# A change to a kernel

A Trainium2 kernel in raw Bass. Each change is traced through the code before it is run; then its result is given, and at the end why.

## The inputs

From the reference program:

~~~python
kernel_name = 'mk_vit_tower_d1_tok_img512_r4_b5b8f3'
~~~

The reference program's inputs, by name, type and shape:

~~~text
x: float32 [64, 112, 112, 3]
L0_tok_conv_w: float32 [16, 16, 15, 128]
L0_tok_conv_b: float32 [128]
L0_tok_gamma: float32 [128]
L0_tok_beta: float32 [128]
L0_tok_dense_w: float32 [128, 128]
L0_tok_dense_b: float32 [128]
L0_attn_gamma: float32 [128]
L0_attn_w_qkv: float32 [128, 1536]
L0_attn_w_out: float32 [512, 128]
L0_ffn_Wg: float32 [128, 8]
L0_ffn_W1: float32 [8, 128, 512]
L0_ffn_b1: float32 [8, 512]
L0_ffn_W2: float32 [8, 512, 128]
L0_ffn_b2: float32 [8, 128]
~~~

## The kernel

This version passes the check below. Parts that the changes do not touch are left out, as marked.

~~~python
from contextlib import ExitStack
import numpy as np
import concourse.bass as bass
from concourse import mybir
F32 = mybir.dt.float32
F32R = mybir.dt.float32r
F16 = mybir.dt.float16
ALU = mybir.AluOpType
ACT = mybir.ActivationFunctionType
AX_X = mybir.AxisListType.X
D = 128
N = 49
IMAGES = 64
GROUPS = 8
GI = IMAGES // GROUPS
T = GI * N
TOKENS = IMAGES * N
PATCH, SIDE, CH = 16, 7, 3
K_CONV = 960
KC = 8
KP = K_CONV // KC
PARTS = 4
PC = KC // PARTS
PAIRS = 4
HD = 64
QT = T // 4
EXPERTS, DFF = 8, 512
FC = EXPERTS * DFF // D
W1_PART = EXPERTS * DFF // GROUPS
TAB = 64
LOG_SCALE = 2.0 ** 20
RMS_FLOOR = (1e-8 ** 2 / D) * 1e-5
C_IDENT, C_CENTRE, C_HEADS, C_HEADROWS, C_NEGID, C_COS, C_SIN = 0, 128, 256, 384, 512, 561, 610
C_WIDTH = C_SIN + 49
V_CONVB, V_GAMMA, V_BETA, V_DENSEB, V_ATTNG, V_B1, V_B2 = 0, 1, 2, 3, 4, 5, 37
V_WIDTH = 45
def vit_tower(nc, patches, shifted_w, vectors, dense_w, w_qkv, w_out, w_gate, w1, w2, consts, out):
    with ExitStack() as ctx:
        def sem(name):
            return ctx.enter_context(nc.semaphore(name))
        def sb(name, shape, dt=F32, scope=ctx):
            return scope.enter_context(nc.sbuf_tensor(name, shape, dt))
        psum = ctx.enter_context(nc.psum_tensor("psum", [128, 8, 512], F32))
# ... lines 44 to 69 left out
        with ExitStack() as own:
# ... lines 71 to 128 left out
            def _(sp):
                for c in range(PARTS):
                    sp.dma_start(shifts[:, c, :, :], shifted_w[:, c, :, :]).then_inc(shifts_in[c], 16)
                    sp.dma_start(patch[:, PC * c:PC * c + PC, :], patches[0, :, PC * c:PC * c + PC, :]).then_inc(patch_in[c], 16)
                sp.dma_start(qkv_raw, w_qkv).then_inc(qkv_in, 16)
                def next_patches(g):
                    for c in range(PARTS):
                        sp.wait_ge(conv_done, (g - 1) * (PARTS) + c + 1)
                        sp.dma_start(patch[:, PC * c:PC * c + PC, :],
                                     patches[bass.ds(g, 1), :, PC * c:PC * c + PC, :].rearrange("a p c t -> p (a c) t")).then_inc(patch_in[c], 16)
                next_patches(1)
                sp.dma_start(w1_raw, w1).then_inc(ffn_in, 16)
                with sp.Fori(2, GROUPS) as g:
                    next_patches(g)
            @block.scalar
            def _(act):
                act.preload_act_table_set("natural_log_exp_and_others")
                act.dma_start(vec[:, :], vectors).then_inc(small_in, 16)
                act.dma_start(const[:, :], consts).then_inc(small_in, 16)
                act.dma_start(dense_raw[:, :], dense_w).then_inc(small_in, 16)
                act.dma_start(wo_sb[:, :, :], w_out).then_inc(attn_in, 16)
                act.dma_start(wg_sb[:, :], w_gate).then_inc(attn_in, 16)
                def leave_conv(g):
                    act.wait_ge(conv_done, (g + 1) * (PARTS))
                    if not (isinstance(g, int) and g == 0):
                        act.wait_ge(var1_done, g)
                    nc.scalar.activation(square[:, :], Y, ACT.Square, bias=conv_bc[:, 0:1]).then_inc(y_out, 1)
                    if not (isinstance(g, int) and g == 0):
                        act.wait_ge(y_normed_done, g)
                    nc.scalar.activation(y[:, :], Y, ACT.Identity, bias=conv_bc[:, 0:1]).then_inc(y_out, 1)
                def norm1(g):
                    act.wait_ge(var1_done, g + 1)
                    nc.scalar.activation(log1[:, :], VAR1, ACT.Ln, bias=eps_conv).then_inc(log1_done, 1)
                    act.wait_ge(log1_done, g + 1)
                    nc.scalar.activation(rstd1[:, :], log1[:, :], ACT.Exp, scale=-0.5).then_inc(rstd1_done, 1)
                def leave_dense(g):
                    act.wait_ge(dense_done, 2 * g + 1)
                    nc.scalar.activation(square2[:, :], CENTRED, ACT.Square, bias=dense_bc[:, 0:1]).then_inc(square2_done, 1)
                    act.wait_ge(dense_done, 2 * g + 2)
                    nc.scalar.activation(residual[:, bass.ds(g * T, T)], PLAIN, ACT.Identity, bias=dense_b[:, 0:1]).then_inc(residual_done, 1)
                def norm2(g):
                    act.wait_ge(floored_done, g + 1)
                    nc.scalar.activation(log2[:, :], floored[:, :], ACT.Ln, scale=LOG_SCALE).then_inc(log2_done, 1)
                    act.wait_ge(log2_done, g + 1)
                    if not (isinstance(g, int) and g == 0):
                        act.wait_ge(normed_done, g)
                    nc.scalar.activation(rstd2[:, :], log2[:, :], ACT.Exp, scale=-0.5, bias=ln_shift).then_inc(rstd2_done, 1)
                def split_w1(i):
                    here = bass.ds(i * W1_PART, W1_PART)
                    nc.scalar.activation(w1_hi[:, here], w1_raw[:, here], ACT.Copy).then_inc(w1_hi_done, 1)
                act.wait_ge(bias_ready, 3)
                leave_conv(0)
                norm1(0)
                act.wait_ge(qkv_steps, 1)
                nc.scalar.activation(wqk_hi[:, 0, :], qkv_raw[:, 0:8 * D], ACT.Copy).then_inc(qkv_hi_done, 1)
                nc.scalar.activation(wv_hi[:, :], qkv_raw[:, 8 * D:12 * D], ACT.Copy).then_inc(qkv_hi_done, 1)
                leave_conv(1)
                leave_dense(0)
                act.wait_ge(ffn_in, 16)
                split_w1(0)
                with act.Fori(2, GROUPS) as g:
                    norm2(g - 2)
                    norm1(g - 1)
                    split_w1(g - 1)
                    leave_conv(g)
                    leave_dense(g - 1)
                norm2(GROUPS - 2)
                norm1(GROUPS - 1)
                split_w1(GROUPS - 1)
                leave_dense(GROUPS - 1)
                norm2(GROUPS - 1)
# ... lines 200 to 240 left out
                def scale1(g):
                    dve.wait_ge(rstd1_done, g + 1)
                    dve.wait_ge(y_out, 2 * g + 2)
                    if not (isinstance(g, int) and g == 0):
                        dve.wait_ge(dense_done, 2 * g)
                    nc.vector.tensor_tensor(y_normed[:, :], y[:, :], rstd1[:, :], ALU.mult).then_inc(y_normed_done, 1)
# ... lines 247 to 269 left out
            def _(pool):
                for t in (k_hi, k_lo, *v_hi, *v_lo):
                    nc.gpsimd.memset(t[:, :, :, :].bitcast(F32), 0.0).then_inc(kv_fill, 1)
                pool.wait_ge(qkv_in, 16)
                pool.wait_ge(small_in, 48)
                nc.gpsimd.tensor_scalar(qkv_raw, qkv_raw, vec[:, V_ATTNG:V_ATTNG + 1], None, ALU.mult).then_inc(qkv_steps, 1)
                pool.wait_ge(qkv_hi_done, 2)
                nc.gpsimd.tensor_tensor(wv_lo[:, :], qkv_raw[:, 8 * D:12 * D], wv_hi[:, :].bitcast(F32), ALU.subtract).then_inc(qkv_steps, 1)
                nc.gpsimd.tensor_tensor(wqk_lo[:, 0, :], qkv_raw[:, 0:8 * D], wqk_hi[:, 0, :].bitcast(F32), ALU.subtract).then_inc(qkv_steps, 1)
                with pool.Fori(0, GROUPS) as i:
                    pool.wait_ge(w1_hi_done, i + 1)
                    here = bass.ds(i * W1_PART, W1_PART)
                    nc.gpsimd.tensor_tensor(w1_lo[:, here], w1_raw[:, here], w1_hi[:, here].bitcast(F32), ALU.subtract).then_inc(qkv_steps, 1)
            @block.tensor
            def _(pe):
                def conv(g, first, last):
                    if first == 0 and not (isinstance(g, int) and g == 0):
                        pe.wait_ge(y_out, 2 * g)
                    for c in range(first, last):
                        if c % PC == 0:
                            pe.wait_ge(patch_in[c // PC], 16 * g + 16)
                            if isinstance(g, int) and g == 0:
                                pe.wait_ge(conv_ready, c // PC + 1)
                        mm = pe.matmul(Y, conv_w[:, c, :], patch[:, c, :], start=(c == 0), stop=(c == KC - 1))
                        if c % PC == PC - 1:
                            mm.then_inc(conv_done, 1)
                def variance1(g):
                    pe.wait_ge(y_out, 2 * g + 1)
                    if not (isinstance(g, int) and g == 0):
                        pe.wait_ge(log1_done, g)
                    pe.matmul(VAR1, ones_mean[:, :], square[:, :], start=True, stop=True).then_inc(var1_done, 1)
                def dense(g):
                    pe.wait_ge(y_normed_done, g + 1)
                    if not (isinstance(g, int) and g == 0):
                        pe.wait_ge(normed_done, g)
                    pe.matmul(CENTRED, dense_c[:, :], y_normed[:, :], start=True, stop=True).then_inc(dense_done, 1)
                    if not (isinstance(g, int) and g == 0):
                        pe.wait_ge(residual_done, g)
                    pe.matmul(PLAIN, dense_g[:, :], y_normed[:, :], start=True, stop=True).then_inc(dense_done, 1)
                def variance2(g):
                    pe.wait_ge(square2_done, g + 1)
                    if not (isinstance(g, int) and g == 0):
                        pe.wait_ge(floored_done, g)
                    pe.matmul(VAR2, ones_mean[:, :], square2[:, :], start=True, stop=True).then_inc(var2_done, 1)
                conv(0, 0, KC)
                pe.wait_ge(dense_ready, 1)
                pe.matmul(BIAS[:, 0:1], centre, vec[:, V_CONVB:V_CONVB + 1], start=True, stop=True)
                pe.matmul(BIAS[:, 1:2], dense_raw[:, :], vec[:, V_BETA:V_BETA + 1], start=True, stop=True).then_inc(bias_mm, 1)
                pe.wait_ge(bias_ready, 2)
                pe.matmul(BIAS[:, 2:3], centre, dense_b[:, :], start=True, stop=True).then_inc(bias_mm, 1)
                pe.wait_ge(fills, 5)
                conv(1, 0, 3)
                variance1(0)
                conv(1, 3, KC)
                dense(0)
                with pe.Fori(2, GROUPS) as g:
                    conv(g, 0, 1)
                    variance2(g - 2)
                    conv(g, 1, 3)
                    variance1(g - 1)
                    conv(g, 3, KC)
                    dense(g - 1)
                variance2(GROUPS - 2)
                variance1(GROUPS - 1)
                dense(GROUPS - 1)
                variance2(GROUPS - 1)
        with ExitStack() as own:
# ... lines 337 to 402 left out
            WIDE = N + 1
            BANK_QK, BANK_SCORES, BANK_V = (RING, RING + 1), RING + 2, RING + 2
            K, Q = 0, 1
            V_ITEMS = GROUPS * GI // 2
            def images(tile, width=N):
                return tile[:, 0:GI * width].rearrange("p (b n) -> p b n", b=GI)
            def before(g, j, back):
                return (g, j - back) if j >= back else (g - 1, j - back + PAIRS)
            def v_item(g, j, odd):
                return (g, j + 1, odd) if j < 3 else (g + 1, 0, 1 - odd)
            def known(g):
                return isinstance(g, int)
            def exists(pair_or_group):
                g = pair_or_group[0] if isinstance(pair_or_group, tuple) else pair_or_group
                return not known(g) or 0 <= g < GROUPS
            LAST = GROUPS - 1
            def out_bank(g):
                return RING + 1 if known(g) and g == LAST else X0
            def spread_bank(g, i):
                if known(g) and g >= LAST - 1:
                    return ((RING, RING + 2), (LG, OUT))[g - (LAST - 1)][i]
                return X0
            FIRST, PAST = 3, GROUPS - 1
# ... lines 426 to 438 left out
            def _(pe):
                def project(g, j, odd, side):
                    n = PAIRS * g + j
                    if j == 0 and side == K:
                        pe.wait_ge(x_lo_done, g + 1)
                    for swapped in range(2):
                        if side == Q:
                            pe.wait_ge(term_done[swapped], n + 1)
                        elif not (known(g) and n == 0):
                            pe.wait_ge(term_done[2 + swapped], n)
                        at = ((1 - side) * PAIRS + j) * D
                        hi, lo = wqk_hi[:, swapped, at:at + D], wqk_lo[:, swapped, at:at + D]
                        to = images(psum[:, BANK_QK[swapped], :], WIDE)
                        pe.matmul(to, hi, x_hi[odd][:, :, 0:WIDE], start=True, stop=False)
                        pe.matmul(to, hi, x_lo[odd][:, :, 0:WIDE], start=False, stop=False)
                        pe.matmul(to, lo, x_hi[odd][:, :, 0:WIDE], start=False, stop=True).then_inc(proj_done, 1)
                def values(g, p, odd):
                    pe.wait_ge(x_lo_done, g + 1)
# ... lines 457 to 466 left out
                    pe.matmul(to, lo, wv_hi[:, :], start=False, stop=False)
                    pe.matmul(to, hi, wv_lo[:, :], start=False, stop=True).then_inc(values_done, 1)
                def scores(g, j):
                    n = PAIRS * g + j
                    pe.wait_ge(qk_hi_done, 3 * n + 3)
                    pe.wait_ge(v_lo_done, min(n + 3, V_ITEMS) if known(g) else n + 3)
                    pe.ldweights(headrows[:, :], tile_position=(0, 0))
                    to = psum[:, BANK_SCORES, :]
# ... lines 475 to 481 left out
                def logits(g, j):
                    n = PAIRS * g + j
                    pe.wait_ge(neg_done, n + 1)
                    pe.wait_ge(low_k_done, 2 * n + 2)
                    pe.wait_ge(low_q_done, n + 1)
                    if not (known(g) and n == 0):
                        pe.wait_ge(prob_done, 2 * n)
                    pe.matmul(psum[:, LG, 0:T], heads_r[:, :], neg_max[:, j % 2, :], start=True, stop=False)
                    for b in range(GI):
                        to = psum[:, LG, b * N:b * N + N]
                        qs = slice(b * N, b * N + N)
                        pe.matmul(to, k_hi[:, j, b, :], q_hi[:, j, qs], start=False, stop=False)
                        pe.matmul(to, k_hi[:, j, b, :], q_lo[:, j, qs], start=False, stop=False)
                        mm = pe.matmul(to, k_lo[:, j, b, :], q_hi[:, j, qs], start=False, stop=(b == GI - 1))
                    mm.then_inc(logits_done, 1)
                def weigh(g, j, odd):
                    n = PAIRS * g + j
                    pe.wait_ge(prob_lo_done, n + 1)
                    if not (known(g) and n == 0):
                        pe.wait_ge(log_den_done, n)
                    pe.matmul(psum[:, DEN, 0:T], headrows[:, :], prob_hi[:, j % 2, :], start=True, stop=False)
                    pe.matmul(psum[:, DEN, 0:T], headrows[:, :], prob_lo[:, j % 2, :], start=False, stop=True).then_inc(den_done, 1)
                    if j == 0:
                        pe.wait_ge(v_lo_done, GI // 2 * (g + 1))
                    if not (known(g) and n == 0):
                        pe.wait_ge(heads_done, n)
                    for b in range(GI):
                        to = psum[:, OUT, b * N:b * N + N]
                        ps = slice(b * N, b * N + N)
                        pe.matmul(to, v_hi[odd][:, b, j, :], prob_hi[:, j % 2, ps], start=True, stop=False)
                        pe.matmul(to, v_hi[odd][:, b, j, :], prob_lo[:, j % 2, ps], start=False, stop=False)
                        mm = pe.matmul(to, v_lo[odd][:, b, j, :], prob_hi[:, j % 2, ps], start=False, stop=True)
                    mm.then_inc(pv_done, 1)
                def project_out(g, j):
                    pe.wait_ge(heads_done, PAIRS * g + j + 1)
                    if j == 0 and not (known(g) and (g == 0 or g == LAST)):
                        pe.wait_ge(log3_done, g)
                    mm = pe.matmul(psum[:, out_bank(g), 0:T], wo_sb[:, j, :], heads_out[:, j, :], start=(j == 0), stop=(j == PAIRS - 1))
                    if j == PAIRS - 1:
                        mm.then_inc(attn_done, 1)
                def centre_h(g):
                    pe.wait_ge(h1_done, g + 1)
                    if not (known(g) and g == 0):
                        pe.wait_ge(top_done, g)
                    pe.matmul(psum[:, X1, 0:T], centre, residual[:, bass.ds(g * T, T)], start=True, stop=True).then_inc(centre_done, 1)
                def variance3(g):
                    pe.wait_ge(square3_done, g + 1)
                    if not (known(g) and g == 0):
                        pe.wait_ge(scales_done, min(2 * g, 2 * (LAST - 1)) if known(g) else 2 * g)
                    if known(g) and g == LAST:
                        pe.wait_ge(log3_done, g)
                    pe.matmul(psum[:, X0, 0:T], ones_mean[:, :], square3[:, :], start=True, stop=True).then_inc(var3_done, 1)
                def router(g):
                    pe.wait_ge(ffn_x_done, g + 1)
                    for t in range(4):
                        mm = pe.matmul(psum[0:QT, X1, 8 * t:8 * t + 8], ffn_x[:, t * QT:t * QT + QT], wg_sb[:, :], start=True, stop=True)
                    mm.then_inc(router_done, 1)
                def spread(g, i):
                    pe.wait_ge(diag_done, 2 * g + i + 1)
                    if i and not (known(g) and g >= LAST - 1):
                        pe.wait_ge(scales_done, 2 * g + 1)
                    elif not (known(g) and g >= LAST - 1):
                        pe.wait_ge(h1_done, g + 2)
                    pe.matmul(psum[:, spread_bank(g, i), 0:T], ones[0:QT, :], weight_diag[:, 4 * i:4 * i + 4, :], start=True, stop=True).then_inc(spread_done, 1)
                def slot(g, j, odd):
                    out_proj = j == 3 and exists(g - 1) and not (known(g) and g > LAST)
                    if exists(g):
                        project(g, j, odd, K)
                    if out_proj:
                        project_out(g - 1, 0)
                    if exists(g) and exists(v_item(g, j, odd)):
                        values(*v_item(g, j, odd))
                    if out_proj:
                        project_out(g - 1, 1)
                    if exists(before(g, j, 2)):
                        logits(*before(g, j, 2))
                    if j == 1 and exists(g - 3):
                        spread(g - 3, 1)
                    if out_proj:
                        project_out(g - 1, 2)
                    if exists(g):
                        project(g, j, odd, Q)
                    if exists(before(g, j, 3)):
                        weigh(*before(g, j, 3), odd if j >= 3 else 1 - odd)
                    if exists(before(g, j, 1)):
                        scores(*before(g, j, 1))
                    if out_proj:
                        project_out(g - 1, 3)
                    if j == 0 and exists(g - 2):
                        centre_h(g - 2)
                    if j == 0 and exists(g - 3):
                        spread(g - 3, 0)
                    if j == 1 and exists(g - 2):
                        variance3(g - 2)
                    if j == 2 and exists(g - 2):
                        router(g - 2)
                    if known(g) and g > LAST:
                        project_out(LAST, j)
# ... lines 580 to 591 left out
            def _(act):
                def high_x(g, odd):
                    if not (known(g) and g < 2):
                        act.wait_ge(proj_done, 4 * PAIRS * (g - 1))
                        act.wait_ge(values_done, GI // 2 * (g - 1))
                    nc.scalar.activation(x_hi[odd][:, :, 0:N], normed[:, bass.ds(g * T, T)].rearrange("p (b n) -> p b n", b=GI),
                                         ACT.Copy).then_inc(x_hi_done, 1)
                def high_q(g, j):
                    act.wait_ge(rope_done, 2 * (PAIRS * g + j) + 2)
                    nc.scalar.activation(q_hi[:, j, :], q_sum[:, j % 2, :], ACT.Copy).then_inc(qk_hi_done, 1)
                def high_k(g, j):
                    n = PAIRS * g + j
# ... lines 604 to 606 left out
                    for h in range(2):
                        rows = slice(TAB * h, TAB * h + TAB)
                        nc.scalar.activation(k_hi[rows, j, :, TAB * h:TAB * h + N],
                                             images(k_sum[rows, j % 2, :]), ACT.Copy).then_inc(qk_hi_done, 1)
                def high_values(g, p, odd):
                    act.wait_ge(values_done, GI // 2 * g + p + 1)
                    if not (known(g) and g < 2):
                        act.wait_ge(pv_done, PAIRS * (g - 1))
                    for b in range(2):
                        for h in range(2):
                            src = psum[TAB * b:TAB * b + N, BANK_V, :].rearrange("p (j h d) -> p j h d", j=PAIRS, h=2)
                            nc.scalar.activation(v_hi[odd][TAB * h:TAB * h + N, 2 * p + b, :, HD * h:HD * h + HD],
                                                 src[:, :, h, :], ACT.Copy).then_inc(v_hi_done, 1)
                def exponent(g, j):
                    n = PAIRS * g + j
                    act.wait_ge(logits_done, n + 1)
                    if not (known(g) and n < 2):
                        act.wait_ge(prob_lo_done, n - 1)
                    nc.scalar.activation(prob[:, j % 2, :], psum[:, LG, 0:T], ACT.Exp, scale=HD ** -0.5).then_inc(prob_done, 1)
                    if not (known(g) and n < 2):
                        act.wait_ge(pv_done, n - 1)
                    nc.scalar.activation(prob_hi[:, j % 2, :], psum[:, LG, 0:T], ACT.Exp, scale=HD ** -0.5).then_inc(prob_done, 1)
                def inverse(g, j):
                    n = PAIRS * g + j
                    act.wait_ge(den_done, n + 1)
                    if not (known(g) and n == 0):
                        act.wait_ge(heads_done, n)
                    nc.scalar.activation(inv_den[:, :], psum[:, DEN, 0:T], ACT.Ln).then_inc(log_den_done, 1)
                    act.wait_ge(log_den_done, n + 1)
                    nc.scalar.activation(inv_den[:, :], inv_den[:, :], ACT.Exp, scale=-1.0).then_inc(inv_done, 1)
                def square_h(g):
                    act.wait_ge(centre_done, g + 1)
                    if not (known(g) and g == 0):
                        act.wait_ge(ffn_x_done, g)
                    nc.scalar.activation(square3[:, :], psum[:, X1, 0:T], ACT.Square).then_inc(square3_done, 1)
                def norm3(g):
                    act.wait_ge(var3_done, g + 1)
                    nc.scalar.activation(rstd3[:, :], psum[:, X0, 0:T], ACT.Ln, bias=eps_ln).then_inc(log3_done, 1)
                    act.wait_ge(log3_done, g + 1)
                    nc.scalar.activation(rstd3[:, :], rstd3[:, :], ACT.Exp, scale=-0.5).then_inc(rstd3_done, 1)
                def router_ratio(g):
                    act.wait_ge(small_done, 4 * g + 1)
                    nc.scalar.activation(ratio[:, :], gap[:, :], ACT.Exp).then_inc(ratio_done, 1)
                def keep_input(g):
                    act.wait_ge(ffn_x_done, g + 1)
                    nc.scalar.activation(normed[:, bass.ds(g * T, T)], ffn_x[:, :], ACT.Copy).then_inc(ffn_in_done, 1)
                def keep_scales(g, i):
                    act.wait_ge(spread_done, 2 * g + i + 1)
                    nc.scalar.activation(scales[:, bass.ds(g, 1), i * T:i * T + T], psum[:, spread_bank(g, i), 0:T].unsqueeze(1), ACT.Copy).then_inc(scales_done, 1)
                def slot(g, j, odd):
                    if exists(before(g, j, 1)):
# ... lines 658 to 692 left out
            def _(dve):
                def low_x(g, odd):
                    dve.wait_ge(x_hi_done, g + 1)
                    if not (known(g) and g < 2):
                        dve.wait_ge(proj_done, 4 * PAIRS * (g - 1))
                        dve.wait_ge(values_done, GI // 2 * (g - 1))
                    nc.vector.tensor_tensor(x_lo[odd][:, :, 0:N], normed[:, bass.ds(g * T, T)].rearrange("p (b n) -> p b n", b=GI),
                                            x_hi[odd][:, :, 0:N].bitcast(F32), ALU.subtract).then_inc(x_lo_done, 1)
                def rope(g, j, side):
                    n = PAIRS * g + j
                    for i, table in ((2 * side, cos), (2 * side + 1, sin)):
                        dve.wait_ge(proj_done, 4 * n + i + 1)
                        if not (known(g) and n == 0):
                            dve.wait_ge(rope_done, 2 * n - 1 + side)
                        nc.vector.tensor_tensor(images(term[:, i, :]), images(psum[:, BANK_QK[i % 2], :], WIDE)[:, :, 0:N], table,
                                                ALU.mult).then_inc(term_done[i], 1)
# ... lines 709 to 716 left out
                def row_maximum(g, j):
                    n = PAIRS * g + j
                    dve.wait_ge(scores_done, n + 1)
                    if not (known(g) and n < 2):
                        dve.wait_ge(neg_done, n - 1)
                    nc.vector.tensor_reduce(row_max[:, j % 2, :], images(psum[:, BANK_SCORES, :]), AX_X, ALU.max).then_inc(max_done, 1)
                def low_prob(g, j):
                    n = PAIRS * g + j
                    dve.wait_ge(prob_done, 2 * n + 2)
                    if not (known(g) and n < 2):
                        dve.wait_ge(pv_done, n - 1)
                    nc.vector.tensor_tensor(prob_lo[:, j % 2, :], prob[:, j % 2, :], prob_hi[:, j % 2, :], ALU.subtract).then_inc(prob_lo_done, 1)
                def normalise(g, j):
                    n = PAIRS * g + j
                    dve.wait_ge(inv_done, n + 1)
                    dve.wait_ge(pv_done, n + 1)
                    if j == 0 and not (known(g) and g == 0):
                        dve.wait_ge(attn_done, g)
                    nc.vector.tensor_tensor(heads_out[:, j, :], psum[:, OUT, 0:T], inv_den[:, :], ALU.mult).then_inc(heads_done, 1)
                def add_residual(g):
                    dve.wait_ge(attn_done, g + 1)
                    here = residual[:, bass.ds(g * T, T)]
                    nc.vector.tensor_tensor(here, psum[:, out_bank(g), 0:T], here, ALU.add).then_inc(h1_done, 1)
                def norm_ffn(g):
                    dve.wait_ge(rstd3_done, g + 1)
                    if not (known(g) and g == 0):
                        dve.wait_ge(ffn_in_done, g)
                    nc.vector.tensor_tensor(ffn_x[:, :], psum[:, X1, 0:T], rstd3[:, :], ALU.mult).then_inc(ffn_x_done, 1)
                def router_top(g):
                    for t in range(4):
                        done = nc.vector.max(out=top[:, t, :], in_=psum[0:QT, X1, 8 * t:8 * t + 8])
                    done.then_inc(top_done, 1)
                    dve.wait_ge(top_done, g + 1)
                    nc.vector.tensor_tensor(gap[:, :], top[:, :, 1], top[:, :, 0], ALU.subtract).then_inc(small_done, 1)
                def weights_sum(g):
                    dve.wait_ge(ratio_done, g + 1)
                    nc.vector.tensor_scalar(den2[:, :], ratio[:, :], 1.0, None, ALU.add).then_inc(small_done, 1)
                def weights_first(g):
                    dve.wait_ge(small_done, 4 * g + 2)
                    nc.vector.reciprocal(weight[:, 0, :], den2[:, :]).then_inc(small_done, 1)
                def weights_second(g):
                    dve.wait_ge(small_done, 4 * g + 3)
                    nc.vector.tensor_tensor(weight[:, 1, :], weight[:, 0, :], ratio[:, :], ALU.mult).then_inc(small_done, 1)
                def weights_diag(g, i):
                    dve.wait_ge(small_done, 4 * g + 4)
                    nc.vector.tensor_tensor(weight_diag[:, 4 * i:4 * i + 4, :], weight[:, i, :].unsqueeze(2).broadcast_to([QT, 4, QT]),
                                            ident[0:QT, 0:QT].unsqueeze(1).broadcast_to([QT, 4, QT]), ALU.mult).then_inc(diag_done, 1)
                def router_weights(g):
                    weights_sum(g)
                    weights_first(g)
                    weights_second(g)
                    weights_diag(g, 0)
                    weights_diag(g, 1)
                def slot(g, j, odd):
                    weigh_last = j == 0 and exists(g - 3)
                    if weigh_last:
                        weights_sum(g - 3)
                    if exists(g):
                        rope(g, j, K)
                    if weigh_last:
                        weights_first(g - 3)
                    if exists(before(g, j, 3)):
                        low_prob(*before(g, j, 3))
                    if weigh_last:
                        weights_second(g - 3)
                    if j == 3 and exists(g - 2):
                        dve.wait_ge(router_done, g - 1)
                    if exists(g - 1):
                        normalise(g - 1, j)
                    if j == 0 and exists(g - 2):
                        add_residual(g - 2)
                    if weigh_last:
                        weights_diag(g - 3, 0)
                    if j == 1 and exists(g - 3):
                        weights_diag(g - 3, 1)
                    if j == 1 and exists(g + 1):
                        low_x(g + 1, 1 - odd)
                    if j == 2 and exists(g - 2):
                        norm_ffn(g - 2)
                    if j == 3 and exists(g - 2):
                        router_top(g - 2)
                    if exists(g) and exists(v_item(g, j, odd)):
                        low_values(*v_item(g, j, odd))
                    if exists(g):
                        rope(g, j, Q)
                    if exists(before(g, j, 1)):
                        row_maximum(*before(g, j, 1))
                for t in (*x_hi, *x_lo):
                    nc.vector.memset(t[:, :, N:TAB].bitcast(F32), 0.0).then_inc(x_fill, 1)
                low_x(0, 0)
# ... lines 807 to 814 left out
            @block.gpsimd
            def _(pool):
                def rope_sum(g, j, side):
                    n = PAIRS * g + j
                    if not (known(g) and n < 2):
                        pool.wait_ge(low_k_done, 2 * (n - 1))
                        pool.wait_ge(low_q_done, n - 1)
                    pool.wait_ge(term_done[2 * side], n + 1)
                    pool.wait_ge(term_done[2 * side + 1], n + 1)
                    to = (k_sum, q_sum)[side]
                    nc.gpsimd.tensor_tensor(to[:, j % 2, :], term[:, 2 * side, :], term[:, 2 * side + 1, :], ALU.add).then_inc(rope_done, 1)
                def low_k(g, j):
                    n = PAIRS * g + j
                    for h in range(2):
                        rows = slice(TAB * h, TAB * h + TAB)
                        pool.wait_ge(qk_hi_done, 3 * n + 1 + h)
                        if h:
                            pool.wait_ge(low_k_done, 2 * n + 1)
                        nc.gpsimd.tensor_tensor(k_lo[rows, j, :, TAB * h:TAB * h + N], images(k_sum[rows, j % 2, :]),
                                                k_hi[rows, j, :, TAB * h:TAB * h + N], ALU.subtract).then_inc(low_k_done, 1)
                    pool.wait_ge(low_k_done, 2 * n + 2)
                def low_q(g, j):
                    n = PAIRS * g + j
                    pool.wait_ge(rope_done, 2 * n + 2)
                    pool.wait_ge(qk_hi_done, 3 * n + 3)
                    nc.gpsimd.tensor_tensor(q_lo[:, j, :], q_sum[:, j % 2, :], q_hi[:, j, :], ALU.subtract).then_inc(low_q_done, 1)
                def negate(g, j):
                    n = PAIRS * g + j
                    pool.wait_ge(max_done, n + 1)
                    if not (known(g) and n < 2):
                        pool.wait_ge(logits_done, n - 1)
                    nc.gpsimd.tensor_tensor(neg_max[:, j % 2, :].rearrange("p (b n) -> p b n", b=GI),
                                            row_max[:, j % 2, :].unsqueeze(2).broadcast_to([128, GI, N]), neg_id, ALU.mult).then_inc(neg_done, 1)
                def slot(g, j):
                    if exists(before(g, j, 2)):
                        negate(*before(g, j, 2))
                    if exists(before(g, j, 1)):
                        low_q(*before(g, j, 1))
                    if exists(g):
                        rope_sum(g, j, K)
                    if exists(before(g, j, 1)):
                        low_k(*before(g, j, 1))
                    if exists(g):
                        rope_sum(g, j, Q)
                for j in range(PAIRS):
                    slot(0, j)
                with pool.Fori(1, GROUPS) as g:
                    for j in range(PAIRS):
                        slot(g, j)
                slot(GROUPS, 0)
                slot(GROUPS, 1)
        two.close()
        with ExitStack() as own:
            DEPTH = 4
            LEAD = 4
            f_hi = sb("f_hi", [128, TOKENS], F32R, own)
            f_lo = sb("f_lo", [128, TOKENS], F32R, own)
            w2_sb = sb("w2_sb", [128, FC, D], F32, own)
            scaled = sb("scaled", [128, DEPTH, 2 * T], F32, own)
            act_out = sb("act_out", [128, DEPTH, 2 * T], F32, own)
            hidden = sb("hidden", [128, DEPTH, T], F32, own)
            result = sb("result", [128, 2, T], F32, own)
            W2_PARTS = 8
            w2_in = [sem(f"w2_in{i}") for i in range(W2_PARTS)]
            f_hi_done = sem("f_hi_done")
            f_split = sem("f_split")
            up_done = sem("up_done")
            scaled_done = sem("scaled_done")
            gelu_done = sem("gelu_done")
            hidden_done = sem("hidden_done")
            down_done = sem("down_done")
            result_done = sem("result_done")
            stored = sem("stored")
            SUM = 7
            block = own.enter_context(nc.Block())
            @block.tensor
            def _(pe):
                def up(g, c):
                    n = FC * g + c
                    if c == 0:
                        pe.wait_ge(f_split, g + 1)
                    if not (isinstance(g, int) and n < DEPTH):
                        pe.wait_ge(scaled_done, n - DEPTH + 1)
                    xs = bass.ds(g * T, T)
                    to = psum[:, c % DEPTH, 0:T]
                    ws = slice(c * D, c * D + D)
                    pe.matmul(to, w1_hi[:, ws], f_hi[:, xs], start=True, stop=False)
                    pe.matmul(to, w1_hi[:, ws], f_lo[:, xs], start=False, stop=False)
                    pe.matmul(to, w1_lo[:, ws], f_hi[:, xs], start=False, stop=True).then_inc(up_done, 1)
                def down(g, c):
                    pe.wait_ge(hidden_done, FC * g + c + 1)
                    if isinstance(g, int) and g == 0 and c % (FC // W2_PARTS) == 0:
                        pe.wait_ge(w2_in[c // (FC // W2_PARTS)], 16)
                    if c == 0 and not (isinstance(g, int) and g == 0):
                        pe.wait_ge(result_done, g)
                    pe.matmul(psum[:, SUM, 0:T], w2_sb[:, c, :], hidden[:, c % DEPTH, :],
                              start=(c == 0), stop=(c == FC - 1)).then_inc(down_done, 1)
                for c in range(LEAD):
                    up(0, c)
                for c in range(LEAD, FC):
                    up(0, c)
                    down(0, c - LEAD)
                pe.wait_ge(w2_in[W2_PARTS - 1], 16)
                with pe.Fori(1, GROUPS) as g:
                    for c in range(FC):
                        up(g, c)
                        if c < LEAD:
                            down(g - 1, FC - LEAD + c)
                        else:
                            down(g, c - LEAD)
                for c in range(FC - LEAD, FC):
                    down(GROUPS - 1, c)
            @block.vector
            def _(dve):
                def split(g):
                    here = bass.ds(g * T, T)
                    nc.vector.tensor_copy(f_hi[:, here], normed[:, here]).then_inc(f_hi_done, 1)
                    dve.wait_ge(f_hi_done, g + 1)
                    nc.vector.tensor_tensor(f_lo[:, here], normed[:, here], f_hi[:, here].bitcast(F32), ALU.subtract).then_inc(f_split, 1)
                def scale(g, c):
                    n = FC * g + c
                    dve.wait_ge(up_done, n + 1)
                    if not (isinstance(g, int) and n < DEPTH):
                        dve.wait_ge(gelu_done, n - DEPTH + 1)
                    nc.vector.tensor_tensor(scaled[:, c % DEPTH, :].rearrange("p (i t) -> p i t", i=2),
                                            psum[:, c % DEPTH, 0:T].unsqueeze(1).broadcast_to([128, 2, T]),
                                            scales[:, bass.ds(g, 1), :].rearrange("p a (i t) -> p (a i) t", i=2),
                                            ALU.mult).then_inc(scaled_done, 1)
                def finish(g):
                    dve.wait_ge(down_done, FC * (g + 1))
                    if not (isinstance(g, int) and g == 0):
                        dve.wait_ge(stored, 16 * g)
                    nc.vector.scalar_tensor_tensor(out=result[:, 0, :], in0=psum[:, SUM, 0:T], scalar=b2_sum,
                                                   in1=residual[:, bass.ds(g * T, T)], op0=ALU.add, op1=ALU.add).then_inc(result_done, 1)
                split(0)
                for c in range(FC):
                    scale(0, c)
                    if c == FC // 2:
                        split(1)
                with dve.Fori(1, GROUPS - 1) as g:
                    for c in range(FC):
                        if c == LEAD:
                            finish(g - 1)
                        scale(g, c)
                        if c == FC // 2:
                            split(g + 1)
                last = GROUPS - 1
                for c in range(FC):
                    if c == LEAD:
                        finish(last - 1)
                    scale(last, c)
                finish(last)
            @block.scalar
            def _(act):
                def gelu(g, c):
                    n = FC * g + c
                    act.wait_ge(scaled_done, n + 1)
                    if not (isinstance(g, int) and n < DEPTH):
                        act.wait_ge(hidden_done, n - DEPTH + 1)
                    nc.scalar.activation(act_out[:, c % DEPTH, :], scaled[:, c % DEPTH, :], ACT.Gelu,
                                         bias=vec[:, V_B1 + c:V_B1 + c + 1]).then_inc(gelu_done, 1)
                act.preload_act_table(ACT.Gelu)
                for c in range(FC):
                    gelu(0, c)
                with act.Fori(1, GROUPS) as g:
                    for c in range(FC):
                        gelu(g, c)
            @block.gpsimd
            def _(pool):
                def add(g, c):
                    n = FC * g + c
                    pool.wait_ge(gelu_done, n + 1)
                    if not (isinstance(g, int) and n < DEPTH):
                        pool.wait_ge(down_done, n - DEPTH + 1)
                    nc.gpsimd.tensor_tensor(hidden[:, c % DEPTH, :], act_out[:, c % DEPTH, 0:T], act_out[:, c % DEPTH, T:2 * T],
                                            ALU.add).then_inc(hidden_done, 1)
                for c in range(FC):
                    add(0, c)
                with pool.Fori(1, GROUPS) as g:
                    for c in range(FC):
                        add(g, c)
            @block.sync
            def _(sp):
                for i in range(W2_PARTS):
                    part = slice(i * FC // W2_PARTS, (i + 1) * FC // W2_PARTS)
                    sp.dma_start(w2_sb[:, part, :], w2[:, part, :]).then_inc(w2_in[i], 16)
                with sp.Fori(0, GROUPS) as g:
                    sp.wait_ge(result_done, g + 1)
                    sp.dma_start(out[:, bass.ds(g * T, T)], result[:, 0, :]).then_inc(stored, 16)
                sp.wait_ge(stored, 16 * GROUPS)
# ... lines 1005 to 1020 left out
def _patch_order():
    return [(a, b) for a in range(-1, PATCH + 1) for b in range(-1, PATCH + 1)
            if not (a in (-1, PATCH) and b in (-1, PATCH))]
# ... lines 1024 to 1033 left out
def _layout_conv(w):
    out = np.zeros((5, PATCH + 2, PATCH + 2, CH, D), w.dtype)
    w = w.reshape(PATCH, PATCH, 5, CH, D)
    for s, (dy, dx) in enumerate(((0, 0), (0, -1), (0, 1), (-1, 0), (1, 0))):
        out[s, 1 + dy:1 + dy + PATCH, 1 + dx:1 + dx + PATCH] = w[:, :, s]
    order = np.array(_patch_order()) + 1
    out = out[:, order[:, 0], order[:, 1]].reshape(5, PARTS, PC, KP, D)
    return np.ascontiguousarray(out.transpose(3, 1, 0, 2, 4).reshape(KP, PARTS, 5, PC * D))
def kernel(x, L0_tok_conv_w, L0_tok_conv_b, L0_tok_gamma, L0_tok_beta, L0_tok_dense_w, L0_tok_dense_b,
# ... lines 1043 to 1045 left out
    def arr(a):
        return np.asarray(a)
# ... lines 1048 to 1067 left out
    ins = [nc.dram_tensor(f"in_{k}", v.shape, mybir.dt.from_np(v.dtype), kind="ExternalInput").ap() for k, v in arrays.items()]
    out = nc.dram_tensor("out_0", (D, TOKENS), F32, kind="ExternalOutput").ap()
# ... lines 1070 to 1074 left out
~~~

## The check

Each version is built for the chip and then run in the instruction-level simulator with its race detector on. The run must end, and the outputs must be finite and agree with the reference within bounds. A version can fail by a data race, a semaphore race, a deadlock, NaN or inf, wrong values, a read of memory that it has not written, or a refusal by the build. The simulator fills memory that was never written with NaN and refuses most reads of bytes that still belong to an earlier tile.

## Change 1, to the kernel above

~~~diff
--- before.py
+++ after.py
@@ -555,12 +555,12 @@
                         project_out(g - 1, 1)
                     if exists(before(g, j, 2)):
                         logits(*before(g, j, 2))
-                    if j == 1 and exists(g - 3):
-                        spread(g - 3, 1)
                     if out_proj:
                         project_out(g - 1, 2)
                     if exists(g):
                         project(g, j, odd, Q)
+                    if j == 1 and exists(g - 3):
+                        spread(g - 3, 1)
                     if exists(before(g, j, 3)):
                         weigh(*before(g, j, 3), odd if j >= 3 else 1 - odd)
                     if exists(before(g, j, 1)):
@@ -773,6 +773,8 @@
                         weights_sum(g - 3)
                     if exists(g):
                         rope(g, j, K)
+                    if j == 1 and exists(g - 3):
+                        weights_diag(g - 3, 1)
                     if weigh_last:
                         weights_first(g - 3)
                     if exists(before(g, j, 3)):
@@ -787,8 +789,6 @@
                         add_residual(g - 2)
                     if weigh_last:
                         weights_diag(g - 3, 0)
-                    if j == 1 and exists(g - 3):
-                        weights_diag(g - 3, 1)
                     if j == 1 and exists(g + 1):
                         low_x(g + 1, 1 - odd)
                     if j == 2 and exists(g - 2):
@@ -866,13 +866,19 @@
         two.close()
         with ExitStack() as own:
             DEPTH = 4
-            LEAD = 4
+            HIDDEN = 8
+            LEAD = 6
+            SPLIT_EVERY = 4
             f_hi = sb("f_hi", [128, TOKENS], F32R, own)
             f_lo = sb("f_lo", [128, TOKENS], F32R, own)
             w2_sb = sb("w2_sb", [128, FC, D], F32, own)
             scaled = sb("scaled", [128, DEPTH, 2 * T], F32, own)
             act_out = sb("act_out", [128, DEPTH, 2 * T], F32, own)
-            hidden = sb("hidden", [128, DEPTH, T], F32, own)
+            hidden = sb("hidden", [128, HIDDEN, T], F32, own)
+            hidden_hi = sb("hidden_hi", [128, 2, T], F32R, own)
+            hidden_lo = sb("hidden_lo", [128, 2, T], F32R, own)
+            w2_hi = sb("w2_hi", [128, FC // SPLIT_EVERY, D], F32R, own)
+            w2_lo = sb("w2_lo", [128, FC // SPLIT_EVERY, D], F32R, own)
             result = sb("result", [128, 2, T], F32, own)
             W2_PARTS = 8
             w2_in = [sem(f"w2_in{i}") for i in range(W2_PARTS)]
@@ -882,10 +888,19 @@
             scaled_done = sem("scaled_done")
             gelu_done = sem("gelu_done")
             hidden_done = sem("hidden_done")
+            w2_hi_done = sem("w2_hi_done")
+            w2_lo_done = sem("w2_lo_done")
+            hidden_hi_done = sem("hidden_hi_done")
+            hidden_lo_done = sem("hidden_lo_done")
             down_done = sem("down_done")
             result_done = sem("result_done")
             stored = sem("stored")
             SUM = 7
+            HIGH_LAG, LOW_LAG = 3, 4
+            def in_parts(c):
+                return c % SPLIT_EVERY == SPLIT_EVERY - 1
+            def part_count(g, c):
+                return FC // SPLIT_EVERY * g + c // SPLIT_EVERY
             block = own.enter_context(nc.Block())
             @block.tensor
             def _(pe):
@@ -902,13 +917,23 @@
                     pe.matmul(to, w1_hi[:, ws], f_lo[:, xs], start=False, stop=False)
                     pe.matmul(to, w1_lo[:, ws], f_hi[:, xs], start=False, stop=True).then_inc(up_done, 1)
                 def down(g, c):
+                    if c == 0 and not (isinstance(g, int) and g == 0):
+                        pe.wait_ge(result_done, g)
+                    to = psum[:, SUM, 0:T]
+                    if in_parts(c):
+                        part = part_count(g, c)
+                        if isinstance(g, int) and g == 0:
+                            pe.wait_ge(w2_lo_done, part + 1)
+                        pe.wait_ge(hidden_lo_done, part + 1)
+                        w = c // SPLIT_EVERY
+                        pe.matmul(to, w2_hi[:, w, :], hidden_hi[:, w % 2, :], start=False, stop=False)
+                        pe.matmul(to, w2_hi[:, w, :], hidden_lo[:, w % 2, :], start=False, stop=False)
+                        pe.matmul(to, w2_lo[:, w, :], hidden_hi[:, w % 2, :], start=False, stop=(c == FC - 1)).then_inc(down_done, 1)
+                        return
                     pe.wait_ge(hidden_done, FC * g + c + 1)
                     if isinstance(g, int) and g == 0 and c % (FC // W2_PARTS) == 0:
                         pe.wait_ge(w2_in[c // (FC // W2_PARTS)], 16)
-                    if c == 0 and not (isinstance(g, int) and g == 0):
-                        pe.wait_ge(result_done, g)
-                    pe.matmul(psum[:, SUM, 0:T], w2_sb[:, c, :], hidden[:, c % DEPTH, :],
-                              start=(c == 0), stop=(c == FC - 1)).then_inc(down_done, 1)
+                    pe.matmul(to, w2_sb[:, c, :], hidden[:, c % HIDDEN, :], start=(c == 0), stop=False).then_inc(down_done, 1)
                 for c in range(LEAD):
                     up(0, c)
                 for c in range(LEAD, FC):
@@ -940,29 +965,48 @@
                                             psum[:, c % DEPTH, 0:T].unsqueeze(1).broadcast_to([128, 2, T]),
                                             scales[:, bass.ds(g, 1), :].rearrange("p a (i t) -> p (a i) t", i=2),
                                             ALU.mult).then_inc(scaled_done, 1)
+                def low_w2(w):
+                    dve.wait_ge(w2_hi_done, w + 1)
+                    c = SPLIT_EVERY * w + SPLIT_EVERY - 1
+                    nc.vector.tensor_tensor(w2_lo[:, w, :], w2_sb[:, c, :], w2_hi[:, w, :].bitcast(F32), ALU.subtract).then_inc(w2_lo_done, 1)
+                def low_hidden(g, c):
+                    part = part_count(g, c)
+                    dve.wait_ge(hidden_hi_done, part + 1)
+                    if not (isinstance(g, int) and part < 2):
+                        dve.wait_ge(down_done, FC * g + c - 2 * SPLIT_EVERY + 1)
+                    at = c // SPLIT_EVERY % 2
+                    nc.vector.tensor_tensor(hidden_lo[:, at, :], hidden[:, c % HIDDEN, :], hidden_hi[:, at, :].bitcast(F32), ALU.subtract).then_inc(hidden_lo_done, 1)
                 def finish(g):
                     dve.wait_ge(down_done, FC * (g + 1))
                     if not (isinstance(g, int) and g == 0):
                         dve.wait_ge(stored, 16 * g)
                     nc.vector.scalar_tensor_tensor(out=result[:, 0, :], in0=psum[:, SUM, 0:T], scalar=b2_sum,
                                                    in1=residual[:, bass.ds(g * T, T)], op0=ALU.add, op1=ALU.add).then_inc(result_done, 1)
+                def chunk(g, c):
+                    scale(g, c)
+                    at = c - LOW_LAG
+                    if in_parts(at % FC) and not (isinstance(g, int) and g == 0 and at < 0):
+                        if isinstance(g, int) and g == 0:
+                            low_w2(at // SPLIT_EVERY)
+                        low_hidden(g if at >= 0 else g - 1, at % FC)
                 split(0)
                 for c in range(FC):
-                    scale(0, c)
+                    chunk(0, c)
                     if c == FC // 2:
                         split(1)
                 with dve.Fori(1, GROUPS - 1) as g:
                     for c in range(FC):
                         if c == LEAD:
                             finish(g - 1)
-                        scale(g, c)
+                        chunk(g, c)
                         if c == FC // 2:
                             split(g + 1)
                 last = GROUPS - 1
                 for c in range(FC):
                     if c == LEAD:
                         finish(last - 1)
-                    scale(last, c)
+                    chunk(last, c)
+                low_hidden(last, FC - 1)
                 finish(last)
             @block.scalar
             def _(act):
@@ -973,20 +1017,38 @@
                         act.wait_ge(hidden_done, n - DEPTH + 1)
                     nc.scalar.activation(act_out[:, c % DEPTH, :], scaled[:, c % DEPTH, :], ACT.Gelu,
                                          bias=vec[:, V_B1 + c:V_B1 + c + 1]).then_inc(gelu_done, 1)
+                def high_w2(w):
+                    c = SPLIT_EVERY * w + SPLIT_EVERY - 1
+                    act.wait_ge(w2_in[c // (FC // W2_PARTS)], 16)
+                    nc.scalar.activation(w2_hi[:, w, :], w2_sb[:, c, :], ACT.Copy).then_inc(w2_hi_done, 1)
+                def high_hidden(g, c):
+                    part = part_count(g, c)
+                    act.wait_ge(hidden_done, FC * g + c + 1)
+                    if not (isinstance(g, int) and part < 2):
+                        act.wait_ge(down_done, FC * g + c - 2 * SPLIT_EVERY + 1)
+                    nc.scalar.activation(hidden_hi[:, c // SPLIT_EVERY % 2, :], hidden[:, c % HIDDEN, :], ACT.Copy).then_inc(hidden_hi_done, 1)
+                def chunk(g, c):
+                    gelu(g, c)
+                    at = c - HIGH_LAG
+                    if in_parts(at % FC) and not (isinstance(g, int) and g == 0 and at < 0):
+                        if isinstance(g, int) and g == 0:
+                            high_w2(at // SPLIT_EVERY)
+                        high_hidden(g if at >= 0 else g - 1, at % FC)
                 act.preload_act_table(ACT.Gelu)
                 for c in range(FC):
-                    gelu(0, c)
+                    chunk(0, c)
                 with act.Fori(1, GROUPS) as g:
                     for c in range(FC):
-                        gelu(g, c)
+                        chunk(g, c)
+                high_hidden(GROUPS - 1, FC - 1)
             @block.gpsimd
             def _(pool):
                 def add(g, c):
                     n = FC * g + c
                     pool.wait_ge(gelu_done, n + 1)
-                    if not (isinstance(g, int) and n < DEPTH):
-                        pool.wait_ge(down_done, n - DEPTH + 1)
-                    nc.gpsimd.tensor_tensor(hidden[:, c % DEPTH, :], act_out[:, c % DEPTH, 0:T], act_out[:, c % DEPTH, T:2 * T],
+                    if not (isinstance(g, int) and n < HIDDEN):
+                        pool.wait_ge(down_done, n - HIDDEN + 1)
+                    nc.gpsimd.tensor_tensor(hidden[:, c % HIDDEN, :], act_out[:, c % DEPTH, 0:T], act_out[:, c % DEPTH, T:2 * T],
                                             ALU.add).then_inc(hidden_done, 1)
                 for c in range(FC):
                     add(0, c)
~~~

### Trace

1. The diff, hunk by hunk.
   - PE stage-two `slot`: `spread(g - 3, 1)` moves after `project(g, j, odd, Q)` (PSUM X0, `diag_done`, `spread_done`).
   - DVE stage-two `slot`: `weights_diag(g - 3, 1)` moves up behind `rope(g, j, K)` (`weight_diag[:, 4:8]`).
   - Constants and buffers: `HIDDEN = 8`, `LEAD` 4 to 6, `SPLIT_EVERY = 4`. `hidden` has 8 slots. New are `hidden_hi`, `hidden_lo` (2 slots each) and `w2_hi`, `w2_lo` (8 slots each).
   - Four semaphores, `HIGH_LAG, LOW_LAG = 3, 4`, `in_parts`, `part_count`.
   - PE `down`: every fourth chunk becomes three F32R matmuls into bank `SUM`.
   - DVE: `low_w2`, `low_hidden`, `chunk`, and a tail `low_hidden(last, FC - 1)`.
   - ACT: `high_w2`, `high_hidden`, `chunk`, and a tail `high_hidden(GROUPS - 1, FC - 1)`.
   - GpSimd `add`: hidden slots modulo 8, wait on `down_done` at n - 7.

2. Moved diag and spread. `weights_diag(g-3,1)` waits `small_done, 4 * g + 4` in its own group's numbering. The fourth increment comes from `weights_second`, which DVE issued in slot j = 0. The overwritten half was last read by `spread(g-4,1)`, one slot group earlier on PE. `rope(g,1,K)` runs just before the diag and waits `proj_done` for a later PE matmul. The Trainium skill's TensorE page states that matmuls complete in program order, so that spread has finished its read.
   Could PE be stuck at project Q before the spread? Project Q waits `term_done[0]` and `[1]`, both incremented by rope K, which precedes the diag on DVE. The spread still precedes `variance3(g-2)`, so the X0 hand-over by `scales_done` keeps its order. The place of `keep_scales` in ACT's `slot` is left out and is not judged here.

3. Sizes. `FC = 8*512/128 = 32`, `T = 392`. Growth per partition: hidden 4*392*4 = 6272, `hidden_hi` and `hidden_lo` 6272 together, `w2_hi` and `w2_lo` 8*128*4*2 = 8192. That is 20736 bytes. The total cannot be formed, since the outer allocations are left out.

4. New operands. ACT Copy from SBUF fp32 to an F32R SBUF tensor has the form of `split_w1`. GpSimd touches only SBUF. The two inputs of each new subtract span all 128 partitions, so both start in quadrant 0. The accumulating matmuls are three F32R products between fp32 products. `down(g,0)` has `start=True` and chunk 31 has the last `stop`. All write the same 392 columns of bank 7, so one accumulation group is open there.

5. Ring `hidden`, 8 slots. `add(0,8)` rewrites slot 0 and waits `down_done >= 1`, so `down(0,0)` has read it. For split chunk 3, `add(0,11)` waits `down_done >= 4`; `down(0,3)` followed `hidden_lo_done >= 1`, which followed `hidden_hi_done >= 1`. Both readers of slot 3 are therefore done.
   For `hidden_hi`, chunk 11 reuses slot 0: its wait is `11 - 8 + 1 = 4`, and the increment is on the last of the three matmuls of chunk 3. The same wait guards `hidden_lo`. For group 1, chunk 3: 32 + 3 - 7 = 28, which is chunk 27's down. That also has w = 6 and slot 0, as has w = 0, so the ring agrees.

6. Deadlock with LEAD 6. PE issues `up(n)`, then `down(n-6)`. `up(n)` needs scale n-4, which needs gelu n-8 and hence no down later than the ring allows. `add(n)` needs `down(n-8)`, issued behind `up(n-2)`. For n-6 = 3, `down(0,3)` follows `up(0,9)` and needs `low_hidden(0,3)`, issued after `scale(0,7)`; that needs only `up(0,7)`. ACT issues `high_hidden(0,3)` after `gelu(0,6)`, and it needs `add(0,3)`.
   At a group border, `finish(g-1)` sits before `scale(g,6)`. It needs `down(g-1,31)`, issued after `up(g,5)`, which needs `scale(g,1)`. The last low half is issued after `scale(g,3)`. `down(g,0)` follows `up(g,6)`, which needs `scale(g,2)`, and waits for `result_done >= g`. No cycle appears.

7. Who writes each slot of `w2_hi` and `w2_lo`? `down` uses `w = c // SPLIT_EVERY`, so c = 3, 7, ..., 31 gives w = 0 to 7.
   On ACT, `high_w2(at // SPLIT_EVERY)` is called only under `if isinstance(g, int) and g == 0`, with `at = c - HIGH_LAG`. For c = 0..31, at runs from -3 to 28. The in-part values not below zero are 3, 7, 11, 15, 19, 23, 27, giving w = 0..6. At c = 2, at = -1 is skipped for g = 0.
   Chunk 31 of group 0 is taken up by the `Fori` at g = 1, c = 2: at = -1, `at % FC` = 31. There g is a loop register, so the guard is false and only `high_hidden(g - 1, 31)` is issued. The tail also calls only `high_hidden(GROUPS - 1, FC - 1)`. So `high_w2(7)` is never issued.

8. DVE likewise. With lag 4, at in group 0 runs to 27, giving w = 0..6. In the loop, at c = 3, at = -1 and the guard is false again. `low_w2(7)` is never issued, and `w2_lo_done` ends at 7.

9. Does PE read slot 7, or does it hang on that count? `pe.wait_ge(w2_lo_done, part + 1)` is issued only when g is the integer 0. The Python loop over group 0 ends at `down(0, 25)`. Chunk 31 is reached as `down(g - 1, FC - LEAD + c)` at c = 5 inside the Fori, so g - 1 is symbolic and no such wait is emitted. The highest wait emitted is for c = 23, `part + 1` = 6, which is met. PE therefore does not hang and issues `pe.matmul(to, w2_hi[:, 7, :], hidden_hi[:, 1, :], ...)` and then the `w2_lo[:, 7, :]` product.
   Nothing printed writes either slot under those names: the tensors are new in the last scope and the diff shows all their writers. The outer `w2` DMA goes only to `w2_sb`.

10. Could a group-0 slip be masked later? No later group writes slot 7, so all eight groups read it at chunk 31. What is read is either fill (NaN) or bytes left by a tensor of an earlier closed scope. Both are reads of memory this version never wrote.

11. Remaining places. Chunk 27 (w = 6) in the loop has no `w2_lo_done` wait on PE, but `hidden_lo_done >= 7` covers it: DVE issues `low_w2(6)` before `low_hidden(0,27)` at c = 31.

12. Weighing. The moved spread, the rings and the progress of the engines close. The unwritten weight slot is met on every schedule, at the first `down(0, 31)`, before group 0's result is stored. The forecast is a read of unwritten or stale bytes in `w2_hi[:, 7, :]`. NaN in the output or finite wrong values are the other faces of the same fault if that read is not refused.

Verdict before the run: it reads memory that it has not written, or goes out of bounds (chance of passing: 3 in 100).

### Result

The version read memory that it had not written, or went out of bounds.

~~~text
RuntimeError: Attempt to read data for sbuf tensor w2_hi (id: 82) accessed memory that's potentially conflicting with
  - q_sum (line 42, 
~~~

## Trying a fix

Steps 7 to 9 found this fault: the message's `w2_hi` is unwritten slot 7, and `q_sum` the closed scope's tensor at its bytes; the text is cut there. Repair needs both halves of slot 7 written after group 0's chunks; the patch also puts a PE count of 8 before its Fori.

~~~diff
--- before.py
+++ after.py
@@ -941,4 +941,5 @@
                     down(0, c - LEAD)
                 pe.wait_ge(w2_in[W2_PARTS - 1], 16)
+                pe.wait_ge(w2_lo_done, FC // SPLIT_EVERY)
                 with pe.Fori(1, GROUPS) as g:
                     for c in range(FC):
@@ -995,4 +996,5 @@
                     if c == FC // 2:
                         split(1)
+                low_w2(FC // SPLIT_EVERY - 1)
                 with dve.Fori(1, GROUPS - 1) as g:
                     for c in range(FC):
@@ -1038,4 +1040,5 @@
                 for c in range(FC):
                     chunk(0, c)
+                high_w2(FC // SPLIT_EVERY - 1)
                 with act.Fori(1, GROUPS) as g:
                     for c in range(FC):
~~~

`high_w2(7)` waits only for `w2_in[7]`, and `low_w2(7)` for `w2_hi_done` at 8. PE's new wait follows `up(0, 31)` and `down(0, 25)`; the chunks before the new halves need `down_done` no higher than 24, so no cycle forms. The count 8 also covers slot 6 for chunk 27. No space is added. The remaining risk is a second fault in the F32R products or the group border, which the stopped run never reached. Chance of passing: 89 in 100.

The patched version passed the check.

The run confirms that slot 7's halves were the missing writes and that the borders close; the patched version was not run on a chip. It cures the fault and keeps the split. No run tested the PE wait alone. It adds an order: `up(1, 0)` now waits for `low_w2(7)`, needed first by `down(0, 31)`. "Repair needs" is too strict about the place: the halves could also be issued inside `chunk`, as long as PE's read of slot 7 is ordered after both writes. "which the stopped run never reached" is false for the F32R products of chunks 3 to 27: PE issues them before `down(0, 31)`.

## Why change 1 failed

A slot that a loop reads must be written by an instruction that is really issued, and the read must be ordered after that write. The first half is the check's rule on unwritten memory; the missing write comes from the code. Before the change chunk 31 read `w2_sb`, which a DMA fills, behind the wait on `w2_in[W2_PARTS - 1]`. A chip (not run) would be harmed too: by the code, every group would multiply chunk 31 by leftover bytes.

The trace in hindsight. The forecast was right, and steps 7 to 9 decided it by the real cause. Step 10's open choice between fill and leftover bytes is settled for `w2_hi` in favour of leftover bytes. Step 10 is false in calling both "reads of memory this version never wrote": `rope_sum` writes `q_sum`, so its bytes were written, only not as `w2_hi`.

Step 6 is false in "that needs only `up(0,7)`": `scale(0,7)` also waits `gelu_done` at 7 - 4 + 1 = 4. The conclusion of no cycle is not changed by it.

Step 2 says too widely that `rope(g,1,K)` runs just before the diag: for g = 8 the guard `if exists(g)` leaves `rope` out. The order holds there too, since `router_top(g - 3)` follows a wait on `router_done`, whose matmuls PE issues after `spread(g - 4, 1)`.

Step 11's order for w = 6 on PE is also given directly in the patched version, since `pe.wait_ge(w2_lo_done, FC // SPLIT_EVERY)` waits for 8 before the loop. Step 2 left `keep_scales` unjudged because ACT's `slot` is left out.

To carry over. When one-time preparation of weights is tied to a lagged loop and guarded by a literal first group, list the indices it writes and compare them with those read: the last, whose turn falls in the register loop, can be missing, together with its wait.
